# A change to a kernel

A Trainium2 kernel in raw Bass. Each change is traced through the code before it is run; then its result is given, and at the end why.

## The inputs

From the reference program:

~~~python
kernel_name = 'mk_decoder_preln_d4_seqx_r8_e74a7a'
~~~

The reference program's inputs, by name, type and shape:

~~~text
x: float32 [4, 512, 128]
ctx_1024: float32 [4, 32, 128]
mask_BxSxS2_bk0: bool [4, 512, 32]
mask_SxS2_ik1: int32 [512, 32]
L0_attn_ln1_g: float32 [128]
L0_attn_ln1_b: float32 [128]
L0_attn_wq: float32 [128, 128]
L0_attn_wk: float32 [128, 128]
L0_attn_wv: float32 [128, 128]
L0_attn_wo: float32 [128, 128]
L0_attn_ln2_g: float32 [128]
L0_attn_ln2_b: float32 [128]
L0_attn_w1: float32 [128, 512]
L0_attn_w2: float32 [512, 128]
L0_xattn_Wq: float32 [128, 128]
L0_xattn_Wkv: float32 [128, 256]
L0_xattn_Wproj: float32 [128, 128]
L0_xattn_bproj: float32 [128]
L0_ffn_gate_w: float32 [128, 8]
L0_ffn_gate_b: float32 [8]
L0_ffn_w1: float32 [8, 128, 1024]
L0_ffn_b1: float32 [8, 1024]
L0_ffn_w2: float32 [8, 512, 128]
L0_ffn_b2: float32 [8, 128]
L1_attn_rms_weight: float32 [128]
L1_attn_w_A: float32 [128, 128]
L1_attn_b_A: float32 [128]
L1_attn_w_x: float32 [128, 128]
L1_attn_w_sidegate: float32 [128, 128]
L1_attn_w_output: float32 [128, 128]
L1_attn_w_o: float32 [128, 128]
L1_xattn_Wq: float32 [128, 128]
L1_xattn_Wk: float32 [128, 128]
L1_xattn_Wv: float32 [128, 128]
L1_ffn_norm1_w: float32 [128]
L1_ffn_w1: float32 [512, 128]
L1_ffn_act_scale: float32 [1]
L1_ffn_act_bias: float32 [1]
L1_ffn_norm2_w: float32 [512]
L1_ffn_w2: float32 [128, 512]
L2_attn_qkv_w: float32 [3072, 128]
L2_attn_z_w: float32 [1024, 128]
L2_attn_b_w: float32 [8, 128]
L2_attn_a_w: float32 [8, 128]
L2_attn_conv_w: float32 [3072, 1, 4]
L2_attn_dt_bias: float32 [8]
L2_attn_A_log: float32 [8]
L2_attn_norm_w: float32 [128]
L2_attn_out_w: float32 [128, 1024]
L2_xattn_Wq: float32 [128, 128]
L2_xattn_bq: float32 [128]
L2_xattn_Wk: float32 [128, 128]
L2_xattn_bk: float32 [128]
L2_xattn_Wv: float32 [128, 128]
L2_xattn_bv: float32 [128]
L2_xattn_Wo: float32 [128, 128]
L2_xattn_bo: float32 [128]
L2_ffn_gate_w: float32 [64, 128]
L2_ffn_w_gate: float32 [64, 96, 128]
L2_ffn_w_up: float32 [64, 96, 128]
L2_ffn_w_down: float32 [64, 128, 96]
L3_attn_Wq: float32 [128, 128]
L3_attn_bq: float32 [128]
L3_attn_Wk: float32 [128, 128]
L3_attn_bk: float32 [128]
L3_attn_Wv: float32 [128, 128]
L3_attn_bv: float32 [128]
L3_attn_Wo: float32 [128, 128]
L3_attn_bo: float32 [128]
L3_attn_gamma: float32 [128]
L3_attn_beta: float32 [128]
L3_xattn_Wq: float32 [128, 128]
L3_xattn_bq: float32 [128]
L3_xattn_Wk: float32 [128, 128]
L3_xattn_bk: float32 [128]
L3_xattn_Wv: float32 [128, 128]
L3_xattn_bv: float32 [128]
L3_xattn_Wo: float32 [128, 128]
L3_xattn_bo: float32 [128]
L3_ffn_Wm: float32 [1536, 128]
L3_ffn_Wp: float32 [128, 1536]
L3_ffn_Wc1: float32 [32, 128]
L3_ffn_Wc2: float32 [1536, 32]
~~~

## The kernel

This version passes the check below. Parts that the changes do not touch are left out, as marked.

~~~python
import itertools
from contextlib import ExitStack, contextmanager
import numpy as np
import concourse.bass as bass
from concourse import mybir
ALU = mybir.AluOpType
ACT = mybir.ActivationFunctionType
AX = mybir.AxisListType
F32 = mybir.dt.float32
F32R = mybir.dt.float32r
BF16 = mybir.dt.bfloat16
I32 = mybir.dt.int32
B, S, D, M = 4, 512, 128, 32
T = B * S
P = 128
NT, TB = T // P, S // P
H, HD = 16, 8
LN_EXP = "natural_log_exp_and_others"
MAGIC = 12582912.0
# ... lines 20 to 27 stand in the diff
    pass
def zero(nc):
    nc.clear_and_free_semaphores(counted)
    nc.all_engine_barrier()
    counted.clear()
@contextmanager
def stage(nc, names):
    sems = {n: nc.alloc_semaphore(f"{n}_{nc.next_id()}") for n in names.split()}
    with nc.Block() as block:
        yield block, sems
    counted.extend(sems.values())
    if len(counted) > 80:
        zero(nc)
def after(eng, sem, n):
    if n > 0:
        eng.wait_ge(sem, n)
# ... lines 44 to 50 left out
def sl(i, n=S):
    return slice(i * n, (i + 1) * n)
def norm(nc, k, src, dst, eps, inner=None, scaled=None, onto=None):
    with ExitStack() as mem, stage(nc, "centred squared var ln inv used ratio ln2 inv2 chain") as (block, s):
# ... lines 55 to 89 left out
        def _(dve):
            link = Chain(dve, s["chain"])
            for c in range(B):
# ... lines 93 to 102 left out
                if not inner:
                    nc.vector.tensor_tensor(dst[:, sl(c)], xc[c][:, :], r, ALU.mult).then_inc(s["used"], 1)
# ... lines 105 to 110 left out
                if bias is None:
                    nc.vector.scalar_tensor_tensor(out=dst2[:, sl(c)], in0=dst[:, sl(c)], scalar=gain, in1=t, op0=ALU.mult, op1=ALU.mult).then_inc(s["used"], 1)
# ... lines 113 to 266 left out
def l0_lookup_mlp(nc, k, res, y, x):
# ... lines 268 to 270 left out
    with ExitStack() as mem, stage(nc, names) as (block, s):
# ... lines 272 to 287 left out
        def _(pe):
# ... lines 289 to 300 left out
                nc.tensor.matmul(down_bank[b % 2], w2[:, sl(c, P)], g[i % 4][:, :], start=c == 0, stop=c == C - 1).then_inc(s["down"], 1)
# ... lines 302 to 305 left out
            for i in range(N + 4):
                if i < N:
                    pe.wait_ge(s["h_ready"], i // C + 1)
                    after(pe, s["rounded"], i - 2)
                    nc.tensor.matmul(up_bank[i % 3], w1[:, sl(i % C, P)], y[:, sl(i // C)], start=True, stop=True).then_inc(s["up"], 1)
# ... lines 311 to 354 left out
        def _(dve):
# ... lines 356 to 365 left out
            for i in range(N + 1):
                if i < N:
                    dve.wait_ge(s["up"], i + 1)
# ... lines 369 to 399 left out
def cross_attention(nc, k, x, y, q, pre, names, biased, mask=None, terms=(), spare=False):
# ... lines 401 to 405 left out
    with ExitStack() as mem, stage(nc, sems) as (block, s):
# ... lines 407 to 412 left out
        put = [sb("put", P, BF16) for _ in terms]
# ... lines 414 to 427 left out
        def _(pe):
# ... lines 429 to 488 left out
            def add_up(b):
                pe.wait_ge(s["exps"], G * (b + 1))
# ... lines 491 to 528 left out
        def _(act):
# ... lines 530 to 556 left out
            for j in range(B + 1):
                if j < B:
                    act.wait_ge(s["scored"], j + 1)
                    after(act, s["values"], j - 1)
                    for c in range(G):
                        nc.scalar.activation(p[j % 2][:, sl(c)], lifted[c], ACT.Exp).then_inc(s["exps"], 1)
# ... lines 563 to 571 left out
        def _(dve):
            own = k.w["own_head"].unsqueeze(1).unsqueeze(3).broadcast_to([P, B, G, M])
            ident = k.w["ident32"]
# ... lines 575 to 577 left out
            def maximum(b):
# ... lines 579 to 582 left out
                for half in range(2):
                    src = k.all_ps[:, (4 + 2 * half) * S:(6 + 2 * half) * S].rearrange("p (c t h m) -> p c t h m", c=2, t=TB, m=M)
                    dst = most[b % 2][:, :].rearrange("p (t c r) -> p c t r", t=TB, c=G)[:, 2 * half:2 * half + 2, :, 0:G]
# ... lines 586 to 615 left out
            else:
                nc.vector.tensor_copy(own4[:, :].rearrange("p (h d) -> p h d", h=G), ident[:, 0:G].unsqueeze(2).broadcast_to([P, G, HD])).then_inc(s["consts"], 1)
# ... lines 618 to 651 left out
def split_weights(nc, k, pool, s, wh, wl, J, pairs, loaded, slots):
    pool.wait_ge(k.big_loaded, loaded)
    for m in range(pairs * J):
        j = m % J
        src = k.big[:, 0:3 * J * P].rearrange("p (w j e) -> p w j e", w=3, j=J)[:, :, j, :]
        high, low = (t[:, (m % slots) * 3 * P:][:, 0:3 * P].rearrange("p (w e) -> p w e", w=3) for t in (wh, wl))
        after(pool, s["down"], 2 * (m - slots + 1))
        nc.gpsimd.tensor_copy(high, src).then_inc(s["w_high"], 1)
        pool.wait_ge(s["w_high"], m + 1)
        nc.gpsimd.tensor_tensor(low, src, high.bitcast(F32), ALU.subtract).then_inc(s["w_low"], 1)
# ... lines 662 to 666 left out
def layer2(nc, k, x, y, a, mem_after, late):
    G, C, SLOTS, FOUR, W_COLS = 8, 4, 4, 4, 8 * P + 8
    blocks = [[TB * b + i for b in group for i in range(TB)] for group in EXPERT_GROUPS]
    limits = [(len(bs) * 2 * P + G * (P - 1)) // P for bs in blocks]
    firsts = [sum(limits[:g]) for g in range(len(EXPERT_GROUPS) + 1)]
    N, NB = firsts[-1], max(len(bs) for bs in blocks)
# ... lines 673 to 676 left out
    MIX_AT = {firsts[g + 1] + 13 + 5 * i: b for g, group in enumerate(EXPERT_GROUPS[:-1]) for i, b in enumerate(group) if firsts[g + 1] + 13 + 5 * i < N - 1}
    last = [b for b in range(B) if b not in MIX_AT.values()]
# ... lines 679 to 681 left out
    rows_in, rows_out = k.sorted_rows, [nc.dram_tensor(f"results_{nc.next_id()}", (n * P, D), F32).ap() for n in limits]
    where, share, b2, w8t, out, o = (mem_after.enter_context(nc.sbuf_tensor(f"{n}_{nc.next_id()}", [P, w_], dt)) for n, w_, dt in (("where", 2 * NT, I32), ("share", 2 * NT, F32), ("b2", P, F32), ("w8t", T, F32), ("out", 4 * P, F32), ("o", 2 * S, F32)))
    with ExitStack() as mem, stage(nc, names) as (block, s):
# ... lines 685 to 688 left out
        gt, eq, sel, at = sb("gt", NB * G * G), sb("eq", NB * G * G), sb("sel", 2 * NB * G), sb("at", NB * G)
        oh = [sb("oh", (len(bs) + 1) * G, BF16) for bs in blocks]
        later_bf, ones_bf = sb("later_bf", P, BF16), sb("ones_bf", P, BF16)
        full, need, shift, base = sb("full", G * NB), sb("need", G), sb("shift", G * G), sb("base", G)
        whole, number, passed, expert = sb("whole", NB + max(limits), I32), sb("number", NB + max(limits)), sb("passed", max(limits) * G), sb("expert", max(limits))
# ... lines 694 to 700 left out
        xc, small, spots = k.ps[0:B], (k.ps[4], k.ps[7]), k.ps[5:7]
# ... lines 702 to 704 left out
        def collect(pool, b):
            g = [b in group for group in EXPERT_GROUPS].index(True)
            for slot in range(4):
# ... lines 708 to 713 stand in the diff
            after(pe, late.s["done"], b)
            nc.tensor.matmul(k.ps[7], b2[0:G, :], w8t[0:G, sl(b)], start=True, stop=False)
            for i in range(TB):
                mm = nc.tensor.matmul(k.ps[7][:, sl(i, P)], o[:, b % 2 * S + i * P:][:, 0:P], k.ident, start=False, stop=i == TB - 1)
# ... lines 718 to 731 left out
        late.collect, late.join, late.mix, late.add, late.batches = collect, join, mix, add, last
        @block.sync
        def _(sp):
            def fetch(n):
                sp.wait_ge(s["mapped"], group_of(n) + 1)
# ... lines 737 to 746 left out
            def store(n):
                g = group_of(n)
                sp.wait_ge(s["evicted"], n + 1)
                sp.dma_start(rows_out[g][sl(n - firsts[g], P), :], out[:, sl(n % 4, P)]).then_inc(s[f"stored_{n % 4}"], 16)
# ... lines 751 to 765 left out
        def _(pool):
            nc.gpsimd.iota(whole[:, 0:NB], pattern=[[P, NB]], base=0, channel_multiplier=0).then_inc(s["counted"], 1)
            nc.gpsimd.iota(whole[:, NB:], pattern=[[1, max(limits)]], base=0, channel_multiplier=0).then_inc(s["counted"], 1)
            pool.wait_ge(s["counted"], 2)
            nc.gpsimd.tensor_copy(number[:, :], whole[:, :]).then_inc(s["numbered"], 1)
            for bs, m in zip(blocks, oh):
                nc.gpsimd.memset(m[:, len(bs) * G:], 0.0).then_inc(s["zeroed"], 1)
            nc.gpsimd.tensor_copy(later_bf[:, :], k.w["key_later"]).then_inc(s["zeroed"], 1)
            nc.gpsimd.tensor_copy(ones_bf[:, :], k.ones).then_inc(s["zeroed"], 1)
# ... lines 775 to 783 stand in the diff
                    collect(pool, b)
        @block.tensor
        def _(pe):
# ... lines 787 to 795 left out
            def place(g):
                n = len(blocks[g])
                pe.wait_ge(s["zeroed"], len(blocks) + 2)
                pe.wait_ge(s["chosen"], g + 1)
                nc.tensor.matmul(spots[g][:, 0:(n + 1) * G], later_bf[:, :], oh[g][:, :], start=True, stop=False)
                for i in range(n):
                    later = oh[g][:, sl(i, G)].unsqueeze(1).broadcast_to([P, n - i, G])
                    mm = nc.tensor.matmul(by8(spots[g][:, (i + 1) * G:(n + 1) * G]), ones_bf[:, :], later, start=False, stop=i == n - 1)
                mm.then_inc(s["positions"], 1)
# ... lines 805 to 810 left out
            def inner(n):
# ... lines 812 to 822 left out
                mm.then_inc(s["up"], 1)
            def address(g):
                held = [pe.alloc_register(f"column_{n}_{nc.next_id()}") for n in range(firsts[g], firsts[g + 1])]
                pe.wait_ge(s["addressed"], g + 1)
# ... lines 827 to 848 left out
            pe.wait_ge(s["placed"], len(EXPERT_GROUPS))
# ... lines 850 to 870 left out
        def _(act):
# ... lines 872 to 881 left out
            def exponents(g):
                act.wait_ge(s["shifted"], g + 1)
                nc.scalar.activation(mine(d, g, G), mine(d, g, G), ACT.Exp).then_inc(s["exps"], 1)
# ... lines 885 to 912 left out
        def _(dve):
# ... lines 914 to 947 left out
            def locate(g):
                n, lim = len(blocks[g]), limits[g]
                counts = spots[g][:, n * G:(n + 1) * G]
                square8 = lambda m: m[:, :].rearrange("p (i j) -> p i j", j=G)
                if g == 0:
                    dve.wait_ge(s["numbered"], 1)
                dve.wait_ge(s["positions"], g + 1)
                begun = full[:, :].rearrange("p (e n) -> p e n", e=G)
                link(nc.vector.tensor_tensor(begun, counts.unsqueeze(2).broadcast_to([P, G, NB]), number[:, 0:NB].unsqueeze(1).broadcast_to([P, G, NB]), ALU.is_gt))
                link(nc.vector.tensor_reduce(need[:, :], begun, AX.X, ALU.add))
                link(nc.vector.tensor_tensor(square8(shift), square8(k.w["before8"]), need[:, :].unsqueeze(1).broadcast_to([P, G, G]), ALU.mult))
                link(nc.vector.tensor_reduce(base[:, :], square8(shift), AX.X, ALU.add))
                tiled = base[:, :].unsqueeze(1).broadcast_to([P, n, G])
                link(nc.vector.scalar_tensor_tensor(out=by8(at[:, 0:n * G]), in0=tiled, scalar=float(P), in1=by8(spots[g][:, 0:n * G]), op0=ALU.mult, op1=ALU.add))
                link(pick(spot, g, at[:, 0:n * G]))
                lo = blocks[g][0]
                both = lambda m: m[:, :].rearrange("p (i t) -> p i t", i=2)[:, :, lo:lo + n]
                nc.vector.tensor_copy(both(where), both(spot)).then_inc(s["placed"], 1)
                starts = base[0:1, 1:G].unsqueeze(1).broadcast_to([1, lim, G - 1])
                link(nc.vector.tensor_tensor(passed[0:1, 0:lim * (G - 1)].rearrange("p (n e) -> p n e", e=G - 1), number[0:1, NB:NB + lim].unsqueeze(2).broadcast_to([1, lim, G - 1]), starts, ALU.is_ge))
                link(nc.vector.tensor_reduce(expert[0:1, 0:lim], passed[0:1, 0:lim * (G - 1)].rearrange("p (n e) -> p n e", e=G - 1), AX.X, ALU.add))
                nc.vector.tensor_scalar(first_row[0:1, firsts[g]:firsts[g] + lim], expert[0:1, 0:lim], float(P), None, ALU.mult).then_inc(s["mapped"], 1)
                nc.vector.tensor_scalar(first_col[0:1, 32 * g:32 * g + lim], expert[0:1, 0:lim], float(C * P), None, ALU.mult).then_inc(s["addressed"], 1)
            def shifted(g):
                n = len(blocks[g])
                link(nc.vector.tensor_reduce(mine(mx, g, 1), by8(mine(lg, g)), AX.X, ALU.max))
                nc.vector.tensor_tensor(by8(mine(d, g)), by8(mine(lg, g)), mine(mx, g, 1).unsqueeze(2).broadcast_to([P, n, G]), ALU.subtract).then_inc(s["shifted"], 1)
            def weigh(g):
                n = len(blocks[g])
                dve.wait_ge(s["exps"], g + 1)
# ... lines 978 to 983 left out
            def hidden(n):
                dve.wait_ge(s[f"w_{n % SLOTS}"], 16 * (n // SLOTS + 1))
                after(dve, s["down"], n - 1)
                dve.wait_ge(s["up"], n + 1)
# ... lines 988 to 1015 left out
def layers_2_to_4(nc, k, x, y, a):
    late = Kit()
    names = "stored_0 stored_1 stored_2 stored_3 got_0 got_1 got_2 got_3 scaled mixed joined done"
    late.s = {n: nc.alloc_semaphore(f"{n}_{nc.next_id()}") for n in names.split()}
# ... lines 1020 to 1023 left out
def layers_3_and_4(nc, k, x, y, a, late):
    sems = ("centred squared var ln inv y_ready a_ready keys values kcopied vcopied gates value sig driven gated proj summed "
            "q_ps q scores shifted exps weights turned copied out done chain")
    with ExitStack() as mem, stage(nc, sems) as (block, s):
# ... lines 1028 to 1150 left out
        def _(act):
# ... lines 1152 to 1164 left out
            def sigmoids(b):
                after(act, s["gated"], b - 1)
                for j, (dst, bias) in enumerate(((sd, 0.0), (fg, k.w["L1_attn_b_A"]), (gt, 0.0))):
                    g = 3 * b + j
                    act.wait_ge(s["gates"], g + 1)
                    nc.scalar.activation(dst[b % 2][:, :], gate_bank[g % 2], ACT.Sigmoid, bias=bias).then_inc(s["sig"], 1)
# ... lines 1171 to 1184 left out
            def exps(pair):
                act.wait_ge(s["shifted"], pair + 1)
                nc.scalar.activation(p[pair][:, :], p[pair][:, :], ACT.Exp).then_inc(s["exps"], 1)
# ... lines 1188 to 1227 left out
        def _(dve):
# ... lines 1229 to 1254 left out
            def shift(pair):
# ... lines 1256 to 1258 left out
                nc.vector.tensor_tensor(tile(p[pair][:, :]), scored, wide(most(pair)), ALU.subtract).then_inc(s["shifted"], 1)
            def weigh(pair):
                cur = tile(p[pair][:, :])
                dve.wait_ge(s["exps"], pair + 1)
# ... lines 1263 to 1297 left out
def layer5(nc, k, x, y, a):
    F, C, U, TU = 512, 4, NT // 2, 2
# ... lines 1300 to 1303 left out
    with ExitStack() as mem, stage(nc, names) as (block, s):
# ... lines 1305 to 1331 left out
        def _(pe):
# ... lines 1333 to 1344 left out
            for i in range(-1, U + 3):
# ... lines 1346 to 1371 left out
                if u < U:
                    pe.wait_ge(s["q1_copied"], u + 1)
                    pe.wait_ge(s["quantised"], 2)
                    for t in range(TU):
                        after(pe, s["relu"], TU * (u - 1) + t + 1)
                        nc.tensor.matmul(p_h[t], q1t[u % 2][:, sl(t, P)], q1w[:, :], start=True, stop=True).then_inc(s["up"], 1)
# ... lines 1378 to 1452 left out
        def _(dve):
# ... lines 1454 to 1488 left out
            def relu(u):
                after(dve, s["h"], TU * (u - 2))
                after(dve, s["sums"], TU * (u - 2))
                for t in range(TU):
                    dve.wait_ge(s["up"], TU * u + t + 1)
# ... lines 1494 to 1540 left out
def layer8(nc, k, x, y, a):
    G, F, K8, LAG, R, SLOTS = 64, 96, 8, 2, 2, 3
    J, HALF = G * F // P, NT // 2
    ORDER, DENSE = (2, 3, 0, 1), (2, 3)
    N, PAIRS = 2 * J, -(-WIDE_TILES // 2)
    turns = -(-WIDE_TILES // 4)
# ... lines 1547 to 1553 stand in the diff
    with ExitStack() as mem, stage(nc, names) as (block, s):
        sb = lambda n, w_, dt=F32: mem.enter_context(nc.sbuf_tensor(f"{n}_{nc.next_id()}", [P, w_], dt))
        wd = sb("wd", G * P)
        yh, yl = sb("yh", 2 * S, F32R), sb("yl", 2 * S, F32R)
        wh, wl = sb("wh", SLOTS * 2 * P, F32R), sb("wl", SLOTS * 2 * P, F32R)
        later_bf, ones_bf, picked_bf = sb("later_bf", P, BF16), sb("ones_bf", P, BF16), sb("picked_bf", S, BF16)
        top, mx, every = sb("top", HALF * 8), sb("mx", HALF), sb("every", HALF)
        where, share, spot = sb("where", K8 * HALF, I32), sb("share", K8 * HALF), sb("spot", K8 * HALF)
        need, upto, base = sb("need", G), sb("upto", G), sb("base", G)
        whole, number, codes, expert, first_col = sb("whole", K8 + 1, I32), sb("number", K8 + 1), sb("codes", K8), sb("expert", 1), sb("first_col", 2 * P, I32)
# ... lines 1564 to 1567 left out
        rank, at, o = y[:, 2 * S:3 * S], y[:, 3 * S:4 * S], y[:, 2 * S:4 * S]
# ... lines 1569 to 1572 left out
        sg, h = (lambda n: k.past[:, sl(n % 2)]), (lambda n: a[:, sl(n % 3)])
        tile_sg, tile_h = (lambda p: a[:, sl(p % 2, 2 * F)]), (lambda p: a[:, 4 * F:][:, sl(p % 2, 2 * F)])
        tile_ht = lambda p: a[0:F, 8 * F:][:, sl(p % 2, 2 * P)]
# ... lines 1576 to 1582 stand in the diff
        down_block = lambda m: k.big[:, 2 * G * F + m * P:][:, 0:P]
        spread = lambda n: k.ps[6 + n % 2] if n < 6 else rep[:, (n // 6 % R * 2 + n % 2) * S:][:, 0:S]
        spread_loads = lambda n: 64 * len(range(n // 6 % R or R, n // 6 + 1, R))
# ... lines 1586 to 1593 left out
        def _(sp):
            def bring_rep(q):
                after(sp, s["even"], 3 * (q - R + 1))
                after(sp, s["odd"], 3 * (q - R + 1))
                dst = rep[:, q % R * 2 * S:][:, 0:2 * S]
                for e in range(4):
                    sp.dma_start(dst[32 * e:32 * (e + 1), :], table[4 * q + e:4 * q + e + 1, :].broadcast_to([32, 2 * S])).then_inc(s[f"rep_{q % R}"], 16)
# ... lines 1601 to 1605 left out
            def store(p):
                n = len(tiles(p))
                sp.wait_ge(s["evicted"], p + 1)
                dst = rows_out[2 * p * P:(2 * p + n) * P, :].rearrange("(n p) d -> p n d", p=P)
                sp.dma_start(dst, out(p)[:, 0:n * P].rearrange("p (n d) -> p n d", d=D)).then_inc(s[f"stored_{p % 4}"], 16)
# ... lines 1611 to 1614 left out
            before = (2 * WIDE_SPLIT - 1) // 6 + R
# ... lines 1616 to 1620 left out
            sp.wait_ge(s["scattered"], 16 * K8 * HALF)
# ... lines 1622 to 1630 left out
        def _(pool):
            def split(m):
                after(pool, s["up"], 2 * (m - SLOTS + 1))
# ... lines 1634 to 1639 stand in the diff
            nc.gpsimd.iota(whole[:, 0:K8], pattern=[[P, K8]], base=0, channel_multiplier=0).then_inc(s["counted"], 1)
            nc.gpsimd.iota(whole[:, K8:], pattern=[[1, 1]], base=0, channel_multiplier=1).then_inc(s["counted"], 1)
            pool.wait_ge(s["counted"], 2)
            nc.gpsimd.tensor_copy(number[:, :], whole[:, :]).then_inc(s["numbered"], 1)
            pool.wait_ge(s["numbered"], 1)
            nc.gpsimd.tensor_scalar(codes[:, :], number[:, 0:K8], -float(P), float(K8 * P * P), ALU.mult, ALU.add).then_inc(s["numbered"], 1)
            nc.gpsimd.memset(restart, 1.0).then_inc(s["counted"], 1)
            pool.wait_ge(s["counted"], 3)
# ... lines 1648 to 1666 stand in the diff
            def centre(i):
                nc.tensor.matmul(xc[i], k.w["centre"], x[:, sl(ORDER[i])], start=True, stop=True).then_inc(s["centred"], 1)
            def variance(i):
# ... lines 1670 to 1677 left out
            def turn_tokens(b):
                pe.wait_ge(s["shifted"], 1)
                after(pe, s["rows_ready"], b)
                for i in range(TB):
                    mm = nc.tensor.transpose(k.ps[6][:, sl(i, P)], y[:, b * S + i * P:][:, 0:P], k.ident)
                mm.then_inc(s["rows_ps"], 1)
            def widen():
                pe.wait_ge(s["divided"], 1)
                pe.wait_ge(s["ln"], B)
                for b in range(2):
                    for i in range(TB):
                        mm = nc.tensor.transpose(k.ps[4 + b][0:G, sl(i, P)], sc[0][:, sl(b * TB + i, G)], k.ident)
                    mm.then_inc(s["wt_ps"], 1)
                pe.wait_ge(s["shifted"], 2)
                pe.wait_ge(s["rows_ready"], 2)
                for b in range(2):
# ... lines 1694 to 1704 stand in the diff
                    nc.tensor.matmul(tile(spots[:, (i + 1) * G:]), ones_bf[:, :], later, start=False, stop=i == HALF - 2)
                for i in range(HALF):
# ... lines 1707 to 1714 stand in the diff
                    pe.wait_ge(s["pool_low"], m + 1)
                else:
                    pe.wait_ge(s["dve_low"], m - WIDE_POOLED + 1)
                pe.wait_ge(s["y_low"], b + 1)
                after(pe, s["silu"], n - 1)
                three(nc, gate_bank(n), (part(wh, m, 0), part(wl, m, 0)), (yh, yl), sl(b), True, True).then_inc(s["gate"], 1)
                after(pe, s["h"], n - 1)
# ... lines 1722 to 1727 stand in the diff
                pe.wait_ge(s[f"x_{q % 6}"], 16 * (q // 6 + 1))
                for n in range(min(4, WIDE_TILES - 4 * q)):
                    mm = nc.tensor.transpose(turn_bank[:, sl(n, P)], rows[q % 6][:, sl(n, P)], k.ident)
# ... lines 1731 to 1735 left out
            def tile_gu(p):
                pe.wait_ge(s["laid"], p // 2 + 1)
                after(pe, s["tile_h"], p - 1)
                for i, n in enumerate(tiles(p)):
# ... lines 1740 to 1742 left out
            def tile_flip(p):
                pe.wait_ge(s["tile_h"], p + 1)
                after(pe, s["tile_ht"], p)
                for i, n in enumerate(tiles(p)):
                    mm = nc.tensor.transpose(flip_bank[0:F, sl(i, P)], tile_h(p)[:, sl(i, F)], k.ident)
                mm.then_inc(s["flipped"], 1)
            def tile_down(p):
                pe.wait_ge(s["tile_ht"], p + 1)
                after(pe, s["evicted"], p - 1)
                for i, n in enumerate(tiles(p)):
                    mm = nc.tensor.matmul(down_bank(p)[:, sl(i, P)], tile_ht(p)[:, sl(i, P)], wd[0:F, bass.ds(columns[n][1], P)], start=True, stop=True)
                mm.then_inc(s["tile_down"], 1)
            def join(b):
                pe.wait_ge(s["mixed"], TB * (b + 1))
                for i in range(TB):
                    mm = nc.tensor.matmul(k.ps[6 + b][:, sl(i, P)], o[:, sl(b * TB + i, P)], k.ident, start=True, stop=True)
# ... lines 1759 to 1764 left out
            variance(1)
            centre(3)
# ... lines 1767 to 1784 stand in the diff
            pe.wait_ge(s["addressed"], 2)
            address(0)
# ... lines 1787 to 1800 left out
            for n in range(2 * WIDE_SPLIT, N + LAG):
# ... lines 1802 to 1812 left out
        def _(act):
            def high(b):
                nc.scalar.activation(yh[:, sl(b)], y[:, sl(DENSE[b])], ACT.Copy).then_inc(s["y_high"], 1)
# ... lines 1816 to 1825 left out
            def exponents(i):
                act.wait_ge(s["shifted"], i + 1)
                nc.scalar.activation(sc[i], sc[i], ACT.Exp).then_inc(s["exps"], 1)
            def lay_tokens(b):
                act.wait_ge(s["rows_ps"], b + 1)
                nc.scalar.activation(y[:, sl(b)], k.ps[6], ACT.Copy).then_inc(s["rows_ready"], 1)
            def lay_weights(b):
                act.wait_ge(s["wt_ps"], b + 1)
                nc.scalar.activation(wt[0:G, sl(b)], k.ps[4 + b][0:G, :], ACT.Copy).then_inc(s["wt_ready"], 1)
# ... lines 1835 to 1861 left out
            invert(0)
            invert(1)
# ... lines 1864 to 1884 stand in the diff
                if p == 0:
                    lay(0)
# ... lines 1887 to 1892 left out
            for n in range(2 * WIDE_SPLIT, N):
                silu(n)
        @block.vector
# ... lines 1896 to 1904 stand in the diff
            def shift(i):
                logits = tile(k.ps[6 + i])
                dve.wait_ge(s["logits"], i + 1)
                link(nc.vector.tensor_reduce(mx[:, :], logits, AX.X, ALU.max))
                nc.vector.tensor_tensor(tile(sc[i]), logits, wide(mx), ALU.subtract).then_inc(s["shifted"], 1)
            def total(i):
                dve.wait_ge(s["exps"], i + 1)
                link(nc.vector.tensor_reduce(every[:, :], tile(sc[i]), AX.X, ALU.add))
            def best(i):
                for t in range(HALF):
                    ins = nc.vector.max(top[:, sl(t, 8)], sc[i][:, sl(t, G)])
                link(ins)
            def strike(i):
                for t in range(HALF):
                    ins = nc.vector.match_replace(out=sel[i][:, sl(t, G)], in_to_replace=top[:, sl(t, 8)], in_values=sc[i][:, sl(t, G)], imm_value=-1.0)
                link(ins)
# ... lines 1921 to 1926 left out
            def mark():
                nc.vector.tensor_scalar(sel[1], sel[1], 0.0, None, ALU.is_lt).then_inc(s["picked"], 1)
# ... lines 1929 to 1934 stand in the diff
            def locate():
                dve.wait_ge(s["counts"], 1)
                dve.wait_ge(s["stored"], 128)
                begun = tmp.rearrange("p (e n) -> p e n", e=G)
                link(nc.vector.tensor_tensor(begun, totals[:, 0:G].unsqueeze(2).broadcast_to([P, G, K8]), number[:, 0:K8].unsqueeze(1).broadcast_to([P, G, K8]), ALU.is_gt))
                link(nc.vector.tensor_reduce(need[:, :], begun, AX.X, ALU.add))
                link(nc.vector.tensor_tensor_scan(upto[:, :], restart[:, 0:G], need[:, :], 0.0, ALU.mult, ALU.add))
# ... lines 1942 to 1948 stand in the diff
            def code():
                link(nc.vector.scalar_tensor_tensor(out=tmp, in0=rank, scalar=float(P * P), in1=at, op0=ALU.mult, op1=ALU.add))
            def put():
                for t in range(HALF):
                    ins = nc.vector.max(spot[:, sl(t, K8)], tmp[:, sl(t, G)])
                link(ins)
                coded = spot[:, :].rearrange("p (i c) -> p i c", c=K8)
                link(nc.vector.tensor_tensor(coded, coded, codes[:, :].unsqueeze(1).broadcast_to([P, HALF, K8]), ALU.subtract))
                nc.vector.tensor_copy(where[:, :], spot[:, :]).then_inc(s["placed"], 1)
            def map_tiles():
                link(nc.vector.tensor_scalar(need[:, :], upto[:, :], number[:, K8:], None, ALU.is_le))
                link(nc.vector.tensor_reduce(expert[:, :], need[:, :], AX.X, ALU.add))
                nc.vector.tensor_scalar(expert[:, :], expert[:, :], float(G - 1), None, ALU.min).then_inc(s["mapped"], 1)
            def address():
# ... lines 1963 to 1969 stand in the diff
                    dve.wait_ge(s["wide_ps"], n % 2 + 1)
                else:
                    dve.wait_ge(s[f"rep_{n // 6 % R}"], spread_loads(n))
                nc.vector.tensor_tensor(sg(n), sg(n), spread(n), ALU.mult).then_inc(s["odd" if n % 2 else "even"], 1)
            def hidden(n):
                dve.wait_ge(s["up"], n + 1)
                dve.wait_ge(s["odd" if n % 2 else "even"], n // 2 + 1)
                after(dve, s["down"], n - 2)
                nc.vector.tensor_tensor(h(n), up_bank(n), sg(n), ALU.mult).then_inc(s["h"], 1)
            def split_low(m):
                dve.wait_ge(s["act_high"], m - WIDE_POOLED + 1)
                nc.vector.tensor_tensor(block_dst(wl, m), block_src(m), block_dst(wh, m).bitcast(F32), ALU.subtract).then_inc(s["dve_low"], 1)
# ... lines 1982 to 1987 stand in the diff
                if 2 * m in WIDE_MIX_AT:
                    mix(WIDE_MIX_AT.index(2 * m))
                hidden(2 * m + 1)
                if 2 * m + 1 in WIDE_MIX_AT:
                    mix(WIDE_MIX_AT.index(2 * m + 1))
# ... lines 1993 to 2004 left out
            def mix(i):
                cur = o[:, sl(i, P)]
                dve.wait_ge(s[f"got_{i % 2}"], 16 * K8 * (i // 2 + 1))
                for c in range(K8):
                    row, part_of = found[:, sl(i % 2 * K8 + c, P)], share[:, c * HALF + i:][:, 0:1]
# ... lines 2010 to 2013 left out
                    if c < K8 - 1:
# ... lines 2015 to 2021 left out
            best(0)
            normed(3)
            strike(0)
            keep()
            sum_kept(0)
# ... lines 2027 to 2054 stand in the diff
                    link(nc.vector.tensor_tensor(sc[1], sc[1], sel[1], ALU.mult))
            for p in range(PAIRS + 2):
                if p < PAIRS:
# ... lines 2058 to 2062 left out
                if p >= 8 and p % 4 == 0 and p // 4 - 2 < K8:
# ... lines 2064 to 2066 left out
            for m in range(WIDE_SPLIT, J):
                dense(m)
                if m == WIDE_MIX_AT[TB - 1] // 2 + 2:
                    dve.wait_ge(s["joined"], 1)
                    nc.vector.tensor_tensor(x[:, sl(0)], x[:, sl(0)], k.ps[6], ALU.add).then_inc(s["added"], 1)
            for i in range(2):
                dve.wait_ge(s["down"], N - 1 + i)
                nc.vector.tensor_tensor(x[:, sl(DENSE[i])], x[:, sl(DENSE[i])], sums(i), ALU.add).then_inc(s["done"], 1)
# ... lines 2075 to 2090 left out
        bufs["low"] = bufs["y7"] = sb("low", HH * 64)[:, :]
# ... lines 2092 to 2099 left out
def delta_rule(nc, k, x, y, bufs, g, beta, nbeta, gam, ngam, rest, tot, HH):
# ... lines 2101 to 2117 left out
    with stage(nc, names) as (block, s):
        nn, nt, t, tt, yy, low, y7, state, us, ex, left, z, ss_, rstd_ = (bufs[n] for n in (
            "nn", "nt", "t", "tt", "yy", "low", "y7", "state", "us", "ex", "left", "z", "ss", "rstd"))
        high_logs, low_logs, after_r, g_high, g_low = (bufs[n] for n in ("high_logs", "low_logs", "after", "g_high", "g_low"))
        ea, at, vv, kt, qs = ([bufs[n][u % 2] for u in range(UNITS)] for n in ("ea", "at", "vv", "kt", "qs"))
# ... lines 2123 to 2172 left out
        def _(pool):
# ... lines 2174 to 2180 left out
            nc.gpsimd.memset(low, 0.0).then_inc(s["zeroed"], 1)
# ... lines 2182 to 2249 left out
        def _(pe):
# ... lines 2251 to 2296 left out
            for slot, u, phase, n in steps():
# ... lines 2298 to 2365 left out
                elif phase == MERGE6:
                    pe.wait_ge(s["y_copied"], rise(u, 4))
                    pe.wait_ge(s["tt_new"], merge(u, 3))
                    for h in range(HH):
                        cols = sl(h, C32)
                        for j in (1, 3):
                            rows, up = sl(j, C32), sl(j - 1, C32)
# ... lines 2373 to 2579 left out
                    link(nc.vector.tensor_copy(after_r, k.w["after"]))
# ... lines 2581 to 2607 left out
                    nc.vector.tensor_tensor(at[u][:, sl(n)], ex[:, sl(n)], bank(1 + n), ALU.mult).then_inc(s["at"], 1)
# ... lines 2609 to 2669 left out
def causal_attention(nc, k, x, y, a):
    GROUPS, UNITS, KEEP, LAG = 4, 16, 4, 3
# ... lines 2672 to 2678 left out
    with ExitStack() as mem, stage(nc, names) as (block, s):
# ... lines 2680 to 2695 left out
        def _(pool):
# ... lines 2697 to 2703 left out
            def spread(b):
                pool.wait_ge(s["v_out"], b + 1)
                after(pool, s["summed"], UNITS * (b - 1))
                for odd in range(2):
                    dst = vj[b % 2][:, :].rearrange("p (n e) -> p n e", e=64)[:, :, 40 * odd:40 * odd + 8]
# ... lines 2709 to 2856 left out
        def _(act):
# ... lines 2858 to 2906 left out
            for u in range(B * UNITS):
                w = (TB - u % TB) * P
                for p in range(2):
# ... lines 2910 to 2914 left out
                    dst = pt[u % KEEP][:, sl(p, 2 * S)].rearrange("p (g q) -> p g q", g=2)[:, :, 0:w]
# ... lines 2916 to 2926 left out
        def _(dve):
# ... lines 2928 to 2931 left out
            def most(b, n):
# ... lines 2933 to 2936 left out
                dst = part[:, first:first + 8].rearrange("p (g j) -> p g j", g=2)[:, :, 0:len(js)] if js[1] == 0 else \
# ... lines 2938 to 3015 left out
def layer11(nc, k, x, y, a):
    F, R, K, CAND, ROUNDS = 1536, 32, 512, 32, 6
# ... lines 3018 to 3020 left out
    with ExitStack() as mem:
# ... lines 3022 to 3034 left out
        with stage(nc, sems) as (block, s):
# ... lines 3036 to 3055 left out
            def _(pe):
# ... lines 3057 to 3063 left out
                def up(b, c):
# ... lines 3065 to 3067 left out
                    nc.tensor.matmul(up_bank(n), wm[:, sl(c, P)], y[:, sl(b)], start=True, stop=True).then_inc(s["up"], 1)
# ... lines 3069 to 3072 left out
                    nc.tensor.matmul(down_bank(b), wp[:, sl(c, P)], hs[n], start=c == 0, stop=c == FEW - 1).then_inc(s["down"], 1)
# ... lines 3074 to 3164 left out
                    nc.vector.tensor_scalar(hit_bf[:, :], c1[:, :], float(K), None, ALU.is_ge).then_inc(s["counts"], 1)
# ... lines 3166 to 3172 left out
                    nc.vector.tensor_tensor(base[:, :], base[:, :], digit[:, :], ALU.bitwise_or).then_inc(s["placed"], 1)
# ... lines 3174 to 3178 left out
                nc.vector.tensor_scalar(seen[:, 0:1], c1[:, :], 1.0 / (CAND * B * K), None, ALU.mult).then_inc(s["counts"], 1)
# ... lines 3180 to 3189 left out
                nc.tensor.matmul(k.ps[4 + b % 2][:, :], wp[:, sl(c, P)], h[:, sl(n % 2)], start=c == 0, stop=c == blocks - 1).then_inc(s["down"], 1)
            for n in range(N):
                after(pe, s["act"], n - 3)
                nc.tensor.matmul(k.ps[n % 4][:, :], wm[:, sl(n % blocks, P)], y[:, sl(n // blocks)], start=True, stop=True).then_inc(s["up"], 1)
# ... lines 3194 to 3212 left out
        def mark(dve, link, sem):
            link(nc.vector.tensor_scalar(m[:, :], p[:, :], kth, None, ALU.is_gt, ALU.add, accum_out=c1[:, :]))
            link(nc.vector.tensor_scalar(c2[:, :], c1[:, :], -1.0, float(K), ALU.mult, ALU.add))
            link(nc.vector.tensor_scalar(eq[:, :], p[:, :], kth, None, ALU.is_equal))
            link(nc.vector.tensor_tensor_scan(cum[:, :], k.ones[:, 0:1].broadcast_to([P, F]), eq[:, :], 0.0, ALU.mult, ALU.add))
            link(nc.vector.scalar_tensor_tensor(out=eq[:, :], in0=cum[:, :], scalar=c2[:, :], in1=eq[:, :], op0=ALU.is_le, op1=ALU.mult))
            nc.vector.tensor_tensor(m[:, :], m[:, :], eq[:, :], ALU.add).then_inc(sem, 1)
# ... lines 3220 to 3258 left out
                nc.vector.tensor_scalar(hit[:, :], c1[:, :], float(K), None, ALU.is_ge).then_inc(s["counts"], 1)
# ... lines 3260 to 3329 left out
        k.ps = [k.all_ps[:, sl(i)] for i in range(8)]
        x, y, a = sb("x", T), sb("y", T), sb("a", T)
        pack = sb("pack", ap["pack"].shape[1])
# ... lines 3333 to 3336 left out
        k.mean, k.ones, k.heads, k.ident = k.w["mean"], k.w["ones"], k.w["head_mask"], k.w["ident"]
# ... lines 3338 to 3391 left out
def more_parts(parts, f, vec, kblocks, rows):
# ... lines 3393 to 3420 left out
    up = np.concatenate([wo[16:], wo[:16]])
    parts["L3_attn_Wo_low"], parts["L3_attn_Wo_high"] = np.where(row < 16, wo, 0.0), np.where(row < 16, up, 0.0)
    at = np.arange(P)
# ... lines 3424 to 3439 left out
def more_arrays(arrays, f, kblocks):
    at = np.arange(32)
    low = [(at[:, None] >> (n + 1) == at[None] >> (n + 1)) & (at[:, None] >> n & 1 == 1) & (at[None] >> n & 1 == 0) for n in range(5)]
# ... lines 3443 to 3483 left out
    cols, at = {}, 0
# ... lines 3485 to 3487 left out
    pack = np.concatenate([v.astype(np.float32) for v in parts.values()], axis=1)
# ... lines 3489 to 3501 left out
~~~

## The check

Each version is built for the chip and then run in the instruction-level simulator with its race detector on. The run must end, and the outputs must be finite and agree with the reference within bounds. A version can fail by a data race, a semaphore race, a deadlock, NaN or inf, wrong values, a read of memory that it has not written, or a refusal by the build. The simulator fills memory that was never written with NaN and refuses most reads of bytes that still belong to an earlier tile.

## Change 1, to the kernel above

~~~diff
--- before.py
+++ after.py
@@ -20,8 +20,8 @@
 BIG0_AT = 14336
 EXPERT_GROUPS = ((0, 1), (2, 3))
 WIDE_TILES = (2 * S * 8 + 64 * (P - 1)) // P
-WIDE_SPLIT, WIDE_POOLED, WIDE_PLACE_AT, WIDE_MAP_AT = 26, 6, 6, 13
-WIDE_MIX_AT = [2 * WIDE_SPLIT + 8 + 9 * i // 2 for i in range(8)]
+WIDE_SPLIT, WIDE_POOLED, WIDE_MAP_AT = 24, 6, 13
+WIDE_MIX_AT = [2 * WIDE_SPLIT + 8 + 16 * i // 3 for i in range(8)]
 SORTED = (max(len(g) for g in EXPERT_GROUPS) * 2 * S + 8 * (P - 1)) // P
 counted = []
 class Kit:
@@ -708,6 +708,8 @@
                 pool.wait_ge(late.s[f"stored_{slot}"], 16 * len(range(slot, firsts[g + 1], 4)))
             for t in range(TB * b, TB * b + TB):
                 for i in range(2):
+                    if b not in last:
+                        pool.wait_ge(s["up"], firsts[g + 1] + 3 + (2 * t + i) * 3 // 4)
                     nc.gpsimd.indirect_dma_start(out=found(t, i), out_offset=None, in_=rows_out[g], in_offset=bass.IndirectOffsetOnAxis(where[:, i * NT + t:][:, 0:1], 0)).then_inc(late.s[f"got_{b}"], 16)
         def join(pe, b):
             pe.wait_ge(late.s["mixed"], b + 1)
@@ -775,9 +777,11 @@
             pool.wait_ge(k.cleared, 16 * len(EXPERT_GROUPS))
             for g, bs in enumerate(blocks):
                 pool.wait_ge(s["placed"], g + 1)
-                for t in bs:
+                for n, t in enumerate(bs):
                     pool.wait_ge(s["normed"], t // TB + 1)
                     for i in range(2):
+                        if g:
+                            pool.wait_ge(s["up"], 1 + (2 * n + i) * 3 // 4)
                         nc.gpsimd.indirect_dma_start(out=rows_in[g], out_offset=bass.IndirectOffsetOnAxis(where[:, i * NT + t:][:, 0:1], 0), in_=y[:, sl(t, P)], in_offset=None).then_inc(s[f"scattered_{g}"], 16)
             for b in range(B):
                 if b not in last:
@@ -1547,7 +1551,7 @@
     tiles = lambda p: range(2 * p, min(2 * p + 2, WIDE_TILES))
     names = ("centred squared var ln inv y_ready y_high y_low pool_high pool_low act_high dve_low gate up silu even odd h down done logits shifted exps every_in "
              "divided normal_weights stored chain down_in rep_0 rep_1 "
-             "counted numbered rows_ps rows_ready wt_ps wt_ready wide_ps picked picked_bf counts placed mapped mapped_ps addressed scattered "
+             "counted numbered rows_ps rows_ready wt_ps wt_ready wide_ps picked picked_bf counts situated placed mapped mapped_ps addressed scattered "
              "x_0 x_1 x_2 x_3 x_4 x_5 turned laid tile_gu tile_silu tile_h flipped tile_ht tile_down evicted stored_0 stored_1 stored_2 stored_3 got_0 got_1 mixed joined added")
     table = nc.dram_tensor(f"routing_{nc.next_id()}", (G, 2 * S), F32).ap()
     rows_in, rows_out = k.wide_rows, nc.dram_tensor(f"results_{nc.next_id()}", (WIDE_TILES * P, D), F32).ap()
@@ -1576,7 +1580,7 @@
         sq, rs = ([rep[:, sl(2 * i + n)] for n in range(2)] for i in range(2))
         xc, var = k.ps[0:4], k.ps[4:6]
         gate_bank, up_bank, sums = (lambda n: k.ps[2 * (n % 2)]), (lambda n: k.ps[2 * (n % 2) + 1]), (lambda n: k.ps[4 + n % 2])
-        spots, totals = k.ps[6], k.ps[7]
+        spots, totals, mapped = k.ps[4], k.ps[5], k.ps[7]
         gu_bank, turn_bank, flip_bank, down_bank = (lambda p: k.ps[p % 2]), k.ps[6], k.ps[2], (lambda p: k.ps[(3, 7)[p % 2]])
         gate_up = k.big[:, 0:2 * G * F].rearrange("p (w e f) -> p w e f", w=2, e=G)
         gate_up_cols = k.big[:, 0:2 * G * F].rearrange("p (w c) -> p w c", w=2)
@@ -1634,6 +1638,9 @@
                 nc.gpsimd.tensor_copy(block_dst(wh, m), block_src(m)).then_inc(s["pool_high"], 1)
                 pool.wait_ge(s["pool_high"], m + 1)
                 nc.gpsimd.tensor_tensor(block_dst(wl, m), block_src(m), block_dst(wh, m).bitcast(F32), ALU.subtract).then_inc(s["pool_low"], 1)
+            def low(b):
+                pool.wait_ge(s["y_high"], b + 1)
+                nc.gpsimd.tensor_tensor(yl[:, sl(b)], y[:, sl(DENSE[b])], yh[:, sl(b)].bitcast(F32), ALU.subtract).then_inc(s["y_low"], 1)
             pool.wait_ge(k.big_loaded, 32)
             split(0)
             split(1)
@@ -1648,19 +1655,24 @@
             nc.gpsimd.memset(tile(restart)[:, :, 0:1], 0.0).then_inc(s["numbered"], 1)
             nc.gpsimd.tensor_copy(later_bf[:, :], k.w["key_later"]).then_inc(s["numbered"], 1)
             nc.gpsimd.tensor_copy(ones_bf[:, :], k.ones).then_inc(s["numbered"], 1)
-            for m in range(2, WIDE_POOLED):
+            split(2)
+            low(0)
+            low(1)
+            for m in range(3, WIDE_POOLED):
                 split(m)
             pool.wait_ge(k.wide_cleared, 16 * -(-WIDE_TILES // SORTED))
             pool.wait_ge(s["rows_ready"], 2)
             pool.wait_ge(s["placed"], 1)
             for i in range(HALF):
                 for c in range(K8):
+                    after(pool, s["down"], (i * K8 + c) * 2 // 3)
                     nc.gpsimd.indirect_dma_start(out=rows_in, out_offset=bass.IndirectOffsetOnAxis(where[:, i * K8 + c:][:, 0:1], 0), in_=y[:, sl(i, P)], in_offset=None).then_inc(s["scattered"], 16)
             for slot in range(4):
                 pool.wait_ge(s[f"stored_{slot}"], 16 * len(range(slot, PAIRS, 4)))
             for i in range(HALF):
                 after(pool, s["mixed"], i - 1)
                 for c in range(K8):
+                    pool.wait_ge(s["down"], 2 * WIDE_SPLIT + 1 + (i * K8 + c) * 2 // 3)
                     nc.gpsimd.indirect_dma_start(out=found[:, sl(i % 2 * K8 + c, P)], out_offset=None, in_=rows_out, in_offset=bass.IndirectOffsetOnAxis(where[:, i * K8 + c:][:, 0:1], 0)).then_inc(s[f"got_{i % 2}"], 16)
         @block.tensor
         def _(pe):
@@ -1694,11 +1706,8 @@
                     pe.wait_ge(s["wt_ready"], b + 1)
                     nc.tensor.matmul(k.ps[6 + b], k.w["first_four"][0:G, :], wt[0:G, sl(b)], start=True, stop=True).then_inc(s["wide_ps"], 1)
             def place():
-                pe.wait_ge(s["odd"], 3)
-                pe.wait_ge(s["even"], 3)
                 pe.wait_ge(s["numbered"], 5)
                 pe.wait_ge(s["picked_bf"], 1)
-                pe.wait_ge(s["rows_ready"], 2)
                 nc.tensor.matmul(spots, later_bf[:, :], picked_bf[:, :], start=True, stop=False)
                 for i in range(HALF - 1):
                     later = picked_bf[:, sl(i, G)].unsqueeze(1).broadcast_to([P, HALF - 1 - i, G])
@@ -1707,8 +1716,10 @@
                     mm = nc.tensor.matmul(totals[:, 0:G], ones_bf[:, :], picked_bf[:, sl(i, G)], start=i == 0, stop=i == HALF - 1)
                 mm.then_inc(s["counts"], 1)
             def map_row():
+                pe.wait_ge(s["odd"], 3)
+                pe.wait_ge(s["even"], 3)
                 pe.wait_ge(s["mapped"], 1)
-                nc.tensor.matmul(totals[0:1, 0:P], expert[:, :], k.ident, start=True, stop=True).then_inc(s["mapped_ps"], 1)
+                nc.tensor.matmul(mapped[0:1, 0:P], expert[:, :], k.ident, start=True, stop=True).then_inc(s["mapped_ps"], 1)
             def unit(n):
                 m, b = n // 2, n % 2
                 if m < WIDE_POOLED:
@@ -1722,6 +1733,8 @@
                 three(nc, up_bank(n), (part(wh, m, 1), part(wl, m, 1)), (yh, yl), sl(b), True, True).then_inc(s["up"], 1)
             def down(n):
                 pe.wait_ge(s["h"], n + 1)
+                if n < 2:
+                    pe.wait_ge(s["situated"], 1)
                 nc.tensor.matmul(sums(n), down_block(n // 2), h(n), start=n < 2, stop=n >= N - 2).then_inc(s["down"], 1)
             def turn(q):
                 after(pe, s["laid"], q)
@@ -1767,18 +1780,18 @@
             logits(0)
             variance(2)
             variance(3)
+            unit(0)
             logits(1)
             turn_tokens(0)
             turn_tokens(1)
             pe.wait_ge(s["y_ready"], B)
             widen()
+            place()
             for n in range(2 * WIDE_SPLIT + LAG):
-                if n < 2 * WIDE_SPLIT:
+                if 0 < n < 2 * WIDE_SPLIT:
                     unit(n)
                 if n >= LAG:
                     down(n - LAG)
-                if n == WIDE_PLACE_AT:
-                    place()
                 if n == WIDE_MAP_AT:
                     map_row()
             pe.wait_ge(s["down_in"], 16)
@@ -1864,21 +1877,21 @@
             square(2)
             square(3)
             invert(2)
+            high(0)
             exponents(0)
             invert(3)
-            high(0)
             high(1)
             lay_tokens(0)
             lay_tokens(1)
+            exponents(1)
             lay_weights(0)
             lay_weights(1)
             act.wait_ge(s["normal_weights"], 1)
             for tb in range(4):
                 act.dma_start(table_part(tb, 1), sel_part(tb, 1)).then_inc(s["stored"], 16)
-            exponents(1)
             for n in range(2 * WIDE_SPLIT):
                 silu(n)
-                if n == WIDE_PLACE_AT - 1:
+                if n == 0:
                     act.wait_ge(s["picked"], 1)
                     nc.scalar.activation(picked_bf[:, :], sel[1], ACT.Copy).then_inc(s["picked_bf"], 1)
             for p in range(PAIRS + 1):
@@ -1896,9 +1909,6 @@
         def _(dve):
             link = Chain(dve, s["chain"])
             wide = lambda m: m[:, :].unsqueeze(2).broadcast_to([P, HALF, G])
-            def low(b):
-                dve.wait_ge(s["y_high"], b + 1)
-                nc.vector.tensor_tensor(yl[:, sl(b)], y[:, sl(DENSE[b])], yh[:, sl(b)].bitcast(F32), ALU.subtract).then_inc(s["y_low"], 1)
             def normed(i):
                 dve.wait_ge(s["inv"], i + 1)
                 nc.vector.tensor_tensor(y[:, sl(ORDER[i])], xc[i], rs[i % 2], ALU.mult).then_inc(s["y_ready"], 1)
@@ -1929,6 +1939,7 @@
                 dve.wait_ge(s["picked"], 1)
             def order():
                 dve.wait_ge(s["numbered"], 3)
+                dve.wait_ge(s["y_low"], 2)
                 link(nc.vector.tensor_tensor_scan(rank, restart, sel[1], 0.0, ALU.mult, ALU.add))
             def order_kept():
                 link(nc.vector.tensor_tensor(rank, rank, sel[1], ALU.mult))
@@ -1942,7 +1953,8 @@
                 link(nc.vector.tensor_tensor(base[:, :], upto[:, :], need[:, :], ALU.subtract))
             def situate():
                 tiled = base[:, :].unsqueeze(1).broadcast_to([P, HALF, G])
-                link(nc.vector.scalar_tensor_tensor(out=tile(at), in0=tiled, scalar=float(P), in1=tile(spots), op0=ALU.mult, op1=ALU.add))
+                nc.vector.scalar_tensor_tensor(out=tile(at), in0=tiled, scalar=float(P), in1=tile(spots), op0=ALU.mult, op1=ALU.add).then_inc(s["situated"], 1)
+                dve.wait_ge(s["situated"], 1)
             def weigh(c):
                 link(nc.vector.scalar_tensor_tensor(out=tmp, in0=rank, scalar=float(K8 - c), in1=sc[1], op0=ALU.is_equal, op1=ALU.mult))
                 link(nc.vector.tensor_reduce(share[:, sl(c, HALF)], tile(tmp), AX.X, ALU.add))
@@ -1963,7 +1975,7 @@
                 dve.wait_ge(s["mapped_ps"], 1)
                 for i, width in enumerate((F, P)):
                     dst = first_col[0:1, :].rearrange("p (c w t) -> p c w t", w=2, t=4)[:, :, i]
-                    nc.vector.tensor_scalar(dst, totals[0:1, 0:P].rearrange("p (c t) -> p c t", t=4), float(width), None, ALU.mult).then_inc(s["addressed"], 1)
+                    nc.vector.tensor_scalar(dst, mapped[0:1, 0:P].rearrange("p (c t) -> p c t", t=4), float(width), None, ALU.mult).then_inc(s["addressed"], 1)
             def scale(n):
                 dve.wait_ge(s["silu"], n + 1)
                 if n < 6:
@@ -1982,6 +1994,11 @@
             def dense(m):
                 scale(2 * m)
                 hidden(2 * m)
+                if m == 0:
+                    locate()
+                    situate()
+                    code()
+                    put()
                 scale(2 * m + 1)
                 if WIDE_POOLED <= m + 2 < J:
                     split_low(m + 2)
@@ -2027,28 +2044,19 @@
             nc.vector.tensor_tensor(tile(sc[0]), tile(sc[0]), wide(mx), ALU.mult).then_inc(s["divided"], 1)
             dve.wait_ge(s["divided"], 1)
             nc.vector.transpose(sel[0], sc[0]).then_inc(s["normal_weights"], 1)
-            low(0)
-            low(1)
             shift(1)
+            dve.wait_ge(s["exps"], 2)
+            best(1)
+            strike(1)
+            mark()
+            order()
+            order_kept()
             for m in range(WIDE_SPLIT):
                 dense(m)
-                if m == 0:
+                if m == 1:
+                    map_tiles()
+                if m == 2:
                     total(1)
-                    best(1)
-                if m == 1:
-                    strike(1)
-                    mark()
-                if m == 2:
-                    order()
-                    order_kept()
-                if m == 3:
-                    locate()
-                    situate()
-                if m == 4:
-                    code()
-                    put()
-                if m == 5:
-                    map_tiles()
                 if m == 7:
                     address()
                 if m == 9:
~~~

### Trace

1. Hunks in diff order.
 - Constants: `WIDE_SPLIT` 26→24, `WIDE_PLACE_AT` dropped, `WIDE_MIX_AT` respaced.
 - layer2 `collect`: gathers wait on `up` for b not in `last`.
 - layer2 scatter: group 1 waits on `up`; `n` added by enumerate.
 - layer8 names: `situated` added.
 - Banks: `spots` ps[6]→ps[4], `totals` ps[7]→ps[5], `mapped` = ps[7].
 - Pool: `low(b)` moved here; `split(2)`, then `low(0)`, `low(1)`; scatters and gathers wait on `down`.
 - PE: `place` loses three waits and moves after `widen`; `map_row` gains the odd/even waits; `down` waits `situated`; `unit(0)` goes before `logits(1)`.
 - Act: `high(0)` and `exponents(1)` earlier; `picked_bf` after silu(0).
 - DVE: `low` removed; `order` waits `y_low` 2; `situate` increments `situated`; routing steps moved earlier.

2. Constants. `WIDE_MIX_AT` = 56, 61, 66, 72, 77, 82, 88, 93. J = 64*96/128 = 48 and N = 96, so all lie in the second dense loop (48..95). `2*WIDE_SPLIT` stays even, so bank parity at the hand-over holds. No printed line outside the diff uses `WIDE_PLACE_AT`.

3. layer2 numbers. limits = (8*2*128 + 8*127)//128 = 23; firsts = 0, 23, 46; `MIX_AT` = {36: 0, 41: 1}; last = [2, 3]. `collect(0)` waits `up` ≥ 26 + (2t+i)*3//4, from 26 to 31; `collect(1)` from 32 to 37. `inner(n)` gives one `up` each, 46 in all. Mixing comes at 36 and 41, so there is a margin of about four units. The loop bodies around the mix are left out, but an offset of a few units fits. For b in `last`, which run in a later stage, `if b not in last` skips the wait on `s["up"]`.

4. layer2 scatter. Group 1 waits run from 1 to 1+15*3//4 = 12. Can `inner(0..11)` need group 1's rows? They are group 0 tiles (n < 23), fed from `rows_in[0]`, whose scatters precede and have no new wait. PE's `placed` 2 comes from DVE `locate`, not from Pool. No cycle.

5. `high(0)` before `exponents(0)`. `high` holds no wait; it used to inherit `shifted` 1. It now follows `invert(2)`. Is y batch 2 written? `invert(2)` needs the matmul of `variance(2)`, which PE issues after `logits(0)`. That reads y of batches 2 and 3 (sc[0] is transposed by `widen` for the dense batches), so PE has passed their y_ready. The chain DVE→PE→Act orders it, though the waits inside `logits` and `invert` are left out. `high(1)` still follows `exponents(0)`.

6. `low` on Pool: operands are SBUF only, and the F32R output from a subtract has the form `split` already uses; no PSUM is touched, which the Trainium skill's GPSIMD page forbids. It waits `y_high` b+1. `split(2)` waits `up` ≥ 0, so nothing. `split(3)` needs `up` 2, and comes after `low(1)`. That matters: `up` 2 needs unit(1), after `place`, after `picked_bf`, after DVE's `mark`. `order` wants `y_low` 2, already reachable.

7. `unit(0)` early. It writes ps[0] and ps[1], which were xc[0] and xc[1]. Their last readers are normed(0) and normed(1), with the squares earlier. PE has waited for both at `logits(0)`. It also waits `pool_low` 1 and `y_low` 1: Pool has split(0) done, and Act high(0) needs only variance(2), issued earlier. unit(1) writes ps[2] and ps[3] after `pe.wait_ge(s["y_ready"], B)`. No cycle, no overwritten bank.

8. `place` on ps[4], ps[5]. Earlier users: the variances, whose reads end at `ln` B (waited in `widen`), and the transposes to ps[4+b], read by `lay_weights`. `pe.wait_ge(s["wt_ready"], b + 1)` for b = 0, 1 precedes `place` on the same queue. The removed odd/even and rows_ready waits guarded ps[6]/ps[7] only. `start=True` clears each bank once; the two groups have separate banks, as the Trainium skill's PSUM page wants.

9. First dense trips. Act: lay_tokens, exponents(1) (needs shift(1), which needs logits(2nd), which needs unit(0)), lay_weights, silu(0), picked 1, `picked_bf`. DVE: shift(1), exps 2, best, strike, mark, order, then dense(0): scale(0) needs silu 1 and wide_ps 1; hidden(0) needs `up` 1, given by unit(0). Then locate: counts 1 from `place`, stored 128 (64 of it from Act before silu). PE meanwhile does unit(1), then unit(2), which needs silu 1 and h 1, then down(0), waiting h 1 and situated 1. `situate` depends on no down. Everything advances.

10. Do down(0), down(1) overwrite ps[4]/ps[5] while DVE reads? `locate` reads `totals` before `situate` reads `spots`, and `situated` is incremented by the latter; the links before it order locate. Both downs wait it, closing the bank conflict. `code` reads `at` after `dve.wait_ge(s["situated"], 1)`, replacing the link; the DRAIN alone would not do, by the Trainium skill's VectorE page.

11. `rank` and `at` lie on y batches 2 and 3. Readers: logits(0) (finished), high and low. `dve.wait_ge(s["y_low"], 2)` covers both low reads and, through y_high, the high reads.

12. Strike and order now precede scale(0)'s `wide_ps` wait. Do sel[1], tmp or restart share bytes with `wt` or sc[0], which PE may still read in `widen`? The allocations of sc, sel, tmp, restart and wt are left out. `rank` does not, being y. Nothing printed shows an overlap.

13. `total(1)` at m == 2 reads sc[1]; sc[1] is not multiplied before m == 9. `map_tiles` at m == 1 follows `put`, and overwrites `need` after `base` was formed. PE's map_row at n = 13 needs mapped 1 (given) and odd/even 3, after scale(5), the last PSUM spread reader of ps[7]. `address` at m == 7 reads `mapped` after mapped_ps; hidden(15), done just before, needs unit(15), issued past map_row. PE waits addressed 2 before reusing ps[7].

14. Scatter pacing: the largest wait is 63*2//3 = 42, and the first loop issues 48 downs. Those need rep loads up to q = 7; `before` = 47//6 + 2 = 9 is set ahead of SP's `scattered` wait, though the bring loop itself is left out.

15. Gather pacing: the last gather of mix i waits `down` ≥ 53, 59, 64, 69, 75, 80, 85, 91. Down count d needs h ≥ d and unit(d+1), itself needing h ≥ d. At mix i, DVE has issued h = 57, 62, 67, 73, 78, 83, 89, 94, more each time. unit(92) needs split_low(46), done in dense(44), before mix(7) in dense(46). DVE waits `joined` at m = 72//2+2 = 38; PE's join position is left out.

16. Weighing. No fault is followed to a failure. The riskiest new access is PE's down(0) and down(1) over `spots` and `totals`, closed by `pe.wait_ge(s["situated"], 1)`. The remaining doubt is aliasing and join lines not printed. Forecast: the version should pass.

Verdict before the run: it passes the check (chance of passing: 80 in 100).

### Result

The version passed the check. It also gave the right result on a Trainium2 chip.

## Why change 1 passed

A near version failed with a data race:

~~~text
RaceCondition: Single-core race (core 0)
READ(pack) without proper synchronization with prior op WRITE(pack) which is DVE instruction #1658, but this READ is only synchronized with DVE instructions through #1657.
Prior Instruction I-27379 : DVE TensorTensor wait:S[chain_22110]>=9 out=[dt.float32@pack_set+6018:[[14294, 128], [1, 512]]] in=[dt.float32@bank_set+3584:[[4096, 128], [1, 512]], dt.float32@mx_22164_set:[[8, 128], [1, 8], [0, 64]]] op=AluOpType.subtract  update:S[shifted_22104]++1
Current Instruction I-27380 : DVE Max out=[dt.float32@top_22163_set:[[64, 128], [1, 8]]] in=[dt.float32@pack_set+6018:[[14294, 128], [1, 64]]] 
~~~

From that version to this one:

~~~diff
--- before.py
+++ after.py
@@ -2046,4 +2046,5 @@
             nc.vector.transpose(sel[0], sc[0]).then_inc(s["normal_weights"], 1)
             shift(1)
+            dve.wait_ge(s["exps"], 2)
             best(1)
             strike(1)
~~~

The most fragile place is the start of the moved routing work on DVE. `shift(1)` writes `sc[1]` with a `tensor_tensor` that only does `.then_inc(s["shifted"], 1)`; there is no `link` and no DVE wait on it. `best(1)` then reads `sc[1]` with `nc.vector.max`.

In the kernel before the change, `total(1)` stood between them, and its first line, `dve.wait_ge(s["exps"], i + 1)`, covered the gap. The change moves `total(1)` to `m == 2`, so that wait has to be supplied separately. `dve.wait_ge(s["exps"], 2)` does so: ScalarE's second exponential waits `shifted` 2, rewrites `sc[1]` in place and increments `exps`. The wait therefore orders DVE's write and ScalarE's write before the read.

The near version differs by that line alone. Its message names exactly this pair: DVE `TensorTensor` I-27379, updating `shifted_22104`, and DVE `Max` I-27380 reading the same `pack_set+6018`, synchronized only through #1657. Without the line, the ScalarE write would be unordered with the read too; the message reports only the DVE pair. The rule comes from the message and the VectorE page: same-engine program order does not make a read-after-write safe.

The new PSUM places hold as well: `down` waits `situated` before writing over `spots` and `totals`.

The trace in hindsight. The forecast was right, but the trace reached it without testing the deciding place. Step 9 lists "shift(1), exps 2, best" as an order and never asks what protects `sc[1]` once `total(1)` leaves; step 16 ranks the access that the `situated` wait closes as riskiest instead.

Step 10 carries the PSUM argument and stands. Step 13 stands too: the multiply of `sc[1]` is the line printed directly after the diff's last line, `if m == 9:`, with nothing left out between them.

The open doubt in step 12, aliasing of `sel[1]`, `tmp`, `restart` and `wt`, and the unseen join position in step 15 are settled for the simulated run by the pass; the chip run reports only a right result.

To carry over. When a step whose first line is a semaphore wait moves later, check each instruction left behind that relied on that wait, including a same-engine read of what the preceding VectorE instruction wrote.
